# A change to a kernel

A Trainium2 kernel in raw Bass. Each change is traced through the code before it is run; then its result is given, and at the end why.

## The inputs

From the reference program:

~~~python
kernel_name = 'mk_seq_postln_d1_jaxref_r8_62df2b'
~~~

The reference program's inputs, by name, type and shape:

~~~text
L0_attn_x: float32 [2, 2048, 128]
L0_attn_Wq: float32 [4, 128, 128]
L0_attn_bq: float32 [4, 128]
L0_attn_Wk: float32 [4, 128, 128]
L0_attn_bk: float32 [4, 128]
L0_attn_Wv: float32 [4, 128, 128]
L0_attn_bv: float32 [4, 128]
L0_attn_Wo: float32 [4, 128, 128]
L0_attn_bo: float32 [4, 128]
L0_attn_ln1_s: float32 [4, 128]
L0_attn_ln1_b: float32 [4, 128]
L0_attn_W1: float32 [4, 128, 512]
L0_attn_b1: float32 [4, 512]
L0_attn_W2: float32 [4, 512, 128]
L0_attn_b2: float32 [4, 128]
L0_attn_ln2_s: float32 [4, 128]
L0_attn_ln2_b: float32 [4, 128]
L0_ffn_W_fc: float32 [512, 128]
L0_ffn_ln_w: float32 [512]
L0_ffn_ln_b: float32 [512]
L0_ffn_W_proj: float32 [128, 512]
~~~

## The kernel

This version passes the check below. Parts that the changes do not touch are left out, as marked.

~~~python
from contextlib import ExitStack
import concourse.bass as bass
from concourse import mybir
P = 128
LAYERS = 4
BATCHES = 2
SEQ = 2048
TOKENS = BATCHES * SEQ
BANK = 512
PAIR = 2 * BANK
PAIRS = TOKENS // PAIR
PAIRS_PER_BATCH = PAIRS // BATCHES
FF = 512
FT = FF // P
ROW = 128
ROWS_PER_PAIR = PAIR // ROW
ROWS = PAIRS_PER_BATCH * ROWS_PER_PAIR
JOINT_ROWS = ROWS + ROWS_PER_PAIR
STEPS = LAYERS * BATCHES
LOW = 32
ZEPS = 1e-6
BLOCK_EPS = 1e-6
OUTER_EPS = 1e-5
F32 = mybir.dt.float32
F32R = mybir.dt.float32r
I32 = mybir.dt.int32
ALU = mybir.AluOpType
ACT = mybir.ActivationFunctionType
AX = mybir.AxisListType
WQ, WK, WV, WO, W1, W2 = 0, P, 2 * P, 3 * P, 4 * P, 4 * P + FF
PAR = W2 + FF
BQ, BK, BV, BO, LN1S, LN1B = range(6)
B2, LN2S, LN2B = range(3)
NATT, NOUT = 6, 3
LAYER_COLS = PAR + NATT + NOUT + FT
QKV = 3 * P
RSQRT_STEPS = 10
FOLD_STEPS = 7
RING = 4
ORDER = [("k", 0), ("v", 0), ("q", 0), ("k", 1), ("v", 1), ("q", 1), ("f", 0), ("fold", 0), ("o", 0), ("o", 1),
         ("f", 1), ("c1", 0), ("c2", 0), ("c1", 1), None, ("v1", 0), ("r1", 0), ("r1", 1),
         ("h", 0, 0), ("h", 0, 1), ("h", 0, 2), ("h", 0, 3), ("c2", 1), ("r2", 0), ("h", 1, 0), ("v2", 1),
         ("h", 1, 1), ("h", 1, 2), ("h", 1, 3), None, None, ("r2", 1)]
assert len(ORDER) % RING == 0
OF_STEP_BEFORE = ("f", "c2", "v2", "r2")
HIDDEN = [[("h", p, j) for j in range(FT)] for p in range(PAIRS)]
TURNS = [("f2", 2), ("f2+", 2), ("cx", 0), ("cx", 1), ("f2", 3), ("f2+", 3), ("vx", 0), ("c2", 2), ("c2", 3),
         ("rx", 0), ("rx", 1), ("v2", 1)] + HIDDEN[0] + HIDDEN[1]
TURNS += [("r2", 2), ("r2", 3), ("f", 0), ("f+", 0), ("cx", 2), ("cx", 3), ("g", 0), ("vx", 1), ("g", 1), ("f", 1),
# ... lines 50 to 53 left out
LAST = [key for key in TURNS if key[0][-1] != "+"]
def build(nc, x_in, layers_in, fc_in, proj_in, ffn_ln_in, out):
    with ExitStack() as ctx:
        def sb(name, shape, dt=F32):
            return ctx.enter_context(nc.sbuf_tensor(name, shape, dt))
        def sem(name):
            return ctx.enter_context(nc.semaphore(name))
        x = sb("x", [P, TOKENS])
        xh = sb("xh", [P, TOKENS], F32R)
        xl = sb("xl", [P, TOKENS], F32R)
        y = sb("y", [P, TOKENS])
        s = y
        yc = sb("yc", [P, TOKENS])
# ... lines 67 to 80 left out
        att = sb("att", [P, NATT])
        outp = sb("outp", [P, NOUT])
        b1 = sb("b1", [P, FT])
        minus_b = sb("minus_b", [P, 2])
        b_plus = sb("b_plus", [P, 2])
        ksum = sb("ksum", [P, PAIRS_PER_BATCH])
        kvsum = sb("kvsum", [P, PAIRS_PER_BATCH])
        fold = sb("fold", [P, FOLD_STEPS])
        bias_o = sb("bias_o", [P, 1])
        vv = sb("vv", [JOINT_ROWS, ROW])
        ti = sb("ti", [JOINT_ROWS, ROW], I32)
        tf = sb("tf", [JOINT_ROWS, ROW])
        ry = sb("ry", [JOINT_ROWS, ROW])
        mu = sb("mu", [JOINT_ROWS, ROW])
        rr1 = sb("rr1", [LOW + JOINT_ROWS, ROW], F32R)
        rr2 = sb("rr2", [LOW + ROWS_PER_PAIR, 2, ROW], F32R)
        rr3 = sb("rr3", [LOW + ROWS, ROW], F32R)
# ... lines 98 to 112 left out
        tile = [ctx.enter_context(nc.psum_tensor(f"tile{n}", [P, PAIR], F32)) for n in range(RING)]
# ... lines 114 to 123 left out
        att_ready, w_hi, w_lo, w1_hi, w1_lo, w2_ready, b_ready = (
            sem(n) for n in ("att_ready", "w_hi", "w_lo", "w1_hi", "w1_lo", "w2_ready", "b_ready"))
# ... lines 126 to 129 left out
        y_ready, y_hi, y_lo, c_mm, yc_ready, sq_ready, var_mm, rsqrt, r_ready, r_mm, x_norm, x_new, x_hi, x_lo = (
            {n: sem(f"{name}_{n}") for n in names} for name, names in (
                ("y_ready", "12xz"), ("y_hi", "2"), ("y_lo", "2"), ("c_mm", "12xz"), ("yc_ready", "12xz"), ("sq_ready", "12xz"), ("var_mm", "12xz"),
                ("rsqrt", "12xzg"), ("r_ready", "12xzg"), ("r_mm", "12xz"), ("x_norm", "12xz"), ("x_new", "12"),
                ("x_hi", "12x"), ("x_lo", "12x")))
        squares_of = {"1": sq1, "2": sq2, "x": sq1, "z": sq2}
        def cols(n, p):
            return slice(n * SEQ + p * PAIR, n * SEQ + (p + 1) * PAIR)
        def ge(eng, sem, value):
            if not isinstance(value, int) or value > 0:
                eng.wait_ge(sem, value)
        def slot_of(key):
            return ORDER.index(key) % RING
        def last_slot_of(key):
            return LAST.index(key) % RING
# ... lines 145 to 169 left out
        def _(sp):
            def load_x(p):
                sp.dma_start(x[:, p * PAIR:(p + 1) * PAIR], x_in[:, p * PAIR:(p + 1) * PAIR]).then_inc(x_loaded[p], 16)
            sp.dma_start(raw[:, 0:W1], layers_in[0][:, 0:W1]).then_inc(att_in, 16)
            sp.dma_start(raw[:, PAR:], layers_in[0][:, PAR:]).then_inc(att_in, 16)
            load_x(0)
            load_x(1)
            sp.dma_start(raw[:, W1:PAR], layers_in[0][:, W1:PAR]).then_inc(w_in, 16)
            sp.dma_start(fc, fc_in).then_inc(ffn_in, 16)
            sp.dma_start(proj, proj_in).then_inc(ffn_in, 16)
            sp.dma_start(ffn_norm[:, :], ffn_ln_in).then_inc(ffn_in, 16)
            load_x(2)
            load_x(3)
            with sp.Fori(1, LAYERS) as i:
                sp.wait_ge(w2_ready, 2 * i)
                sp.dma_start(raw[:, :], layers_in[bass.ds(i, 1), :, :].rearrange("a p n -> (a p) n")).then_inc(w_in, 16)
            for n in range(BATCHES):
                sp.wait_ge(c_mm["2"], 2 * (STEPS - BATCHES + n) + 2)
                sp.dma_start(y[:, n * SEQ:(n + 1) * SEQ], x_in[:, n * SEQ:(n + 1) * SEQ]).then_inc(x_again[n], 16)
            for p in range(PAIRS):
                sp.wait_ge(x_norm["z"], p + 1)
                sp.dma_start(out[:, p * PAIR:(p + 1) * PAIR], x[:, p * PAIR:(p + 1) * PAIR]).then_inc(stored, 16)
            sp.wait_ge(stored, 16 * PAIRS)
        @block.gpsimd
        def _(pool):
            pool.memset(center[:, :].bitcast(F32), -1.0 / P).then_inc(zero_ready, 1)
            pool.memset(slide[:, :], 0.0).then_inc(zero_ready, 1)
            pool.memset(slide_ff[:, :], 0.0).then_inc(zero_ready, 1)
            pool.memset(pick[:, :, :].bitcast(F32), 0.0).then_inc(zero_ready, 1)
            pool.memset(rr1[:, :].bitcast(F32), 0.0).then_inc(const_ready, 1)
            pool.memset(rr2[:, :, :].bitcast(F32), 0.0).then_inc(const_ready, 1)
            pool.memset(rr3[:, :].bitcast(F32), 0.0).then_inc(const_ready, 1)
            pool.memset(rr4[:, :, :].bitcast(F32), 0.0).then_inc(const_ready, 1)
            pool.memset(ones[:, :], 1.0).then_inc(const_ready, 1)
            pool.memset(ones_ff[:, :], 1.0 / FF).then_inc(const_ready, 1)
            pool.wait_ge(zero_ready, 4)
            pool.affine_select(out=center[:, :], in_=center[:, :], compare_op=ALU.not_equal, fill=1.0 - 1.0 / P,
                               base=0, pattern=[[-1, P]], channel_multiplier=1).then_inc(const_ready, 1)
            pool.memset(slide[:, JOINT_ROWS - 1:JOINT_ROWS], 1.0 / P).then_inc(const_ready, 1)
            pool.memset(slide_ff[:, JOINT_ROWS - 1:JOINT_ROWS], 1.0 / FF).then_inc(const_ready, 1)
            pool.affine_select(out=pick[:, :, :], in_=pick[:, :, :], compare_op=ALU.not_equal, fill=1.0,
                               base=0, pattern=[[-1, JOINT_ROWS], [0, P]], channel_multiplier=1).then_inc(zero_ready, 1)
            pool.wait_ge(zero_ready, 5)
            pool.affine_select(out=pick[:, :, :], in_=pick[:, :, :], compare_op=ALU.not_equal, fill=1.0,
                               base=-LOW, pattern=[[-1, JOINT_ROWS], [0, P]], channel_multiplier=1).then_inc(const_ready, 1)
            for p in range(PAIRS_PER_BATCH, PAIRS):
                c = cols(p // 2, p % 2)
                pool.wait_ge(x_loaded[p], 16)
                pool.wait_ge(x_hi["2"], p)
                pool.tensor_copy(xh[:, c], x[:, c]).then_inc(x_hi["2"], 1)
                pool.wait_ge(x_hi["2"], p + 1)
                pool.wait_ge(x_lo["2"], p)
                pool.tensor_tensor(xl[:, c], x[:, c], xh[:, c].bitcast(F32), ALU.subtract).then_inc(x_lo["2"], 1)
            def low_sums(n, done):
                for p in range(PAIRS_PER_BATCH):
                    c = cols(n, p)
                    pool.wait_ge(y_hi["2"], done + p + 1)
                    pool.tensor_tensor(xl[:, c], y[:, c], xh[:, c].bitcast(F32), ALU.subtract).then_inc(y_lo["2"], 1)
            def low_parts(n, t):
                low_sums(n, 2 * (t - 1))
                for p in range(PAIRS_PER_BATCH):
                    m = PAIRS + 2 * (t - 1) + p
                    pool.wait_ge(x_hi["2"], m + 1)
                    pool.tensor_tensor(xl[:, cols(n, p)], x[:, cols(n, p)], xh[:, cols(n, p)].bitcast(F32),
                                       ALU.subtract).then_inc(x_lo["2"], 1)
            with pool.Fori(0, LAYERS - 1) as i:
                low_parts(0, 2 * i + 1)
                low_parts(1, 2 * i + 2)
            low_sums(0, 2 * (STEPS - 2))
            low_sums(1, 2 * (STEPS - 1))
            for p in range(PAIRS):
                pool.wait_ge(h_ready, 2 * FT * STEPS + p * FT + 2)
                if p >= 2:
                    pool.wait_ge(g_mm, 2 * (p - 1))
                pool.tensor_tensor(kw[:, p % 2, :], h[:, p % 2, 0:PAIR], h[:, p % 2, PAIR:2 * PAIR],
                                   ALU.add).then_inc(g_part, 1)
                for j in range(2, FT):
                    pool.wait_ge(h_ready, 2 * FT * STEPS + p * FT + j + 1)
                    pool.wait_ge(g_part, p * (FT - 1) + j - 1)
                    pool.tensor_tensor(kw[:, p % 2, :], kw[:, p % 2, :], h[:, p % 2, j * PAIR:(j + 1) * PAIR],
                                       ALU.add).then_inc(g_part, 1)
        @block.scalar
        def _(act):
            def squares(k, slot, n, p, done, reuse=None):
                act.wait_ge(c_mm[k], done + 1)
                if reuse is not None:
                    act.wait_ge(var_mm[k], reuse)
                act.activation(squares_of[k][:, p, :], tile[slot][:, :], ACT.Square).then_inc(sq_ready[k], 1)
                act.activation(yc[:, cols(n, p)], tile[slot][:, :], ACT.Copy).then_inc(yc_ready[k], 1)
            def step(t, n, layer, attend=True, left=True):
                def exps(p):
                    m = 2 * t + p
                    act.wait_ge(k_mm, m + 1)
                    act.activation(kw[:, p, :], tile[slot_of(("k", p))][:, :], ACT.Relu, bias=minus_b[:, 1:2],
                                   scale=-1.0).then_inc(k_neg, 1)
                    act.wait_ge(k_neg, m + 1)
                    act.activation(kw[:, p, :], kw[:, p, :], ACT.Exp, scale=-1.0).then_inc(k_exp, 1)
                    act.wait_ge(q_mm, m + 1)
                    act.activation(qw[:, p, :], tile[slot_of(("q", p))][:, :], ACT.Relu, bias=minus_b[:, 0:1],
                                   scale=-1.0).then_inc(q_neg, 1)
                    act.wait_ge(q_neg, m + 1)
                    act.activation(qw[:, p, :], qw[:, p, :], ACT.Exp, scale=-1.0).then_inc(q_exp, 1)
                def shares(p):
                    act.wait_ge(folded, t * FOLD_STEPS + 3)
                    act.wait_ge(q_max, 2 * t + p + 1)
                    act.activation(s[:, cols(n, p)], s[:, cols(n, p)], ACT.Ln, bias=1.0,
                                   scale=fold[:, 2:3]).then_inc(s_ln, 1)
                def shares_out(p):
                    act.wait_ge(s_ln, 2 * t + p + 1)
                    act.activation(s[:, cols(n, p)], s[:, cols(n, p)], ACT.Exp, scale=-1.0).then_inc(s_ready, 1)
                if attend:
                    act.preload_act_table_set("natural_log_exp_and_others")
# ... lines 282 to 288 left out
                def fed(p):
                    act.wait_ge(f_mm, 2 * (t - 1) + p + 1)
                    act.activation(a2[:, p, :], tile[slot_of(("f", p))][:, :], ACT.Gelu_apprx_tanh,
                                   bias=outp[:, B2:B2 + 1]).then_inc(f_ready, 1)
                def up(p, js):
                    for j in js:
                        act.wait_ge(h_mm, 2 * FT * t + p * FT + j + 1)
                        act.activation(h[:, p, j * PAIR:(j + 1) * PAIR], tile[slot_of(("h", p, j))][:, :],
                                       ACT.Gelu_apprx_tanh, bias=b1[:, j:j + 1]).then_inc(h_ready, 1)
# ... lines 298 to 324 left out
            def last_fed(p):
                m = 2 * STEPS - PAIRS + p
                act.wait_ge(f_mm, m + 1)
                act.activation(a2[:, p % 2, :], tile[last_slot_of(("f2", p))][:, :], ACT.Gelu_apprx_tanh,
                               bias=outp[:, B2:B2 + 1]).then_inc(f_ready, 1)
            def last_squares(k, p):
                first = 2 * STEPS - PAIRS if k == "2" else 0
                reuse = {"2": None, "x": 1 if p >= 2 else None, "z": p - 1 if p >= 2 else None}[k]
                squares(k, last_slot_of((f"c{k}", p)), p // 2, p % 2, first + p, reuse)
# ... lines 334 to 342 left out
            def hidden_squares(p):
                q = p % 2
                if p >= 2:
                    act.wait_ge(s_sum, (p - 1) * (FT - 1))
                    act.wait_ge(g_mm, 2 * (p - 1))
                for j, square in enumerate((a1, qw, kk, a2)):
                    act.wait_ge(h_ready, 2 * FT * STEPS + p * FT + j + 1)
                    act.activation(square[:, q, :], h[:, q, j * PAIR:(j + 1) * PAIR], ACT.Square).then_inc(g_sq, 1)
            def projected(p):
                act.wait_ge(f_mm, 2 * STEPS + p + 1)
                act.activation(yc[:, cols(p // 2, p % 2)], tile[last_slot_of(("f", p))][:, :], ACT.Copy).then_inc(p_out, 1)
            last_fed(2)
            last_squares("x", 0)
# ... lines 356 to 375 left out
            projected(3)
            last_squares("z", 3)
        @block.vector
        def _(dve):
            def rsqrt_of(k, call, src, rows, high, low, eps, variance=None):
                base = call * RSQRT_STEPS
                v, i, f, r = (z[0:rows, :] for z in (vv, ti, tf, ry))
                if variance is None:
                    dve.tensor_scalar(v, src, eps, None, ALU.add).then_inc(rsqrt[k], 1)
                else:
                    variance(rsqrt[k])
                dve.wait_ge(rsqrt[k], base + 1)
                dve.tensor_scalar(i, v.bitcast(I32), 1, None, ALU.logical_shift_right).then_inc(rsqrt[k], 1)
                dve.wait_ge(rsqrt[k], base + 2)
                dve.tensor_scalar(r.bitcast(I32), i, -1.0, float(0x5F3759DF), ALU.mult, ALU.add).then_inc(rsqrt[k], 1)
                dve.wait_ge(rsqrt[k], base + 3)
                dve.tensor_tensor(f, r, r, ALU.mult).then_inc(rsqrt[k], 1)
                dve.wait_ge(rsqrt[k], base + 4)
                dve.scalar_tensor_tensor(f, f, -0.5, v, ALU.mult, ALU.mult).then_inc(rsqrt[k], 1)
                dve.wait_ge(rsqrt[k], base + 5)
                dve.scalar_tensor_tensor(r, f, 1.5, r, ALU.add, ALU.mult).then_inc(rsqrt[k], 1)
                dve.wait_ge(rsqrt[k], base + 6)
                dve.tensor_tensor(f, r, r, ALU.mult).then_inc(rsqrt[k], 1)
                dve.wait_ge(rsqrt[k], base + 7)
                dve.tensor_tensor(f, f, v, ALU.mult).then_inc(rsqrt[k], 1)
                dve.wait_ge(rsqrt[k], base + 8)
                dve.scalar_tensor_tensor(f, f, -10.0 / 3, f, ALU.add, ALU.mult).then_inc(rsqrt[k], 1)
                dve.wait_ge(rsqrt[k], base + 9)
                dve.scalar_tensor_tensor(r, f, 5.0, r, ALU.add, ALU.mult).then_inc(rsqrt[k], 1)
                dve.wait_ge(rsqrt[k], base + RSQRT_STEPS)
                dve.tensor_scalar(high, r, 0.375, None, ALU.mult).then_inc(r_ready[k], 1)
                dve.wait_ge(r_ready[k], 2 * call + 1)
                dve.scalar_tensor_tensor(low, r, 0.375, high.bitcast(F32), ALU.mult, ALU.subtract).then_inc(r_ready[k], 1)
            def normed(k, slot, n, p, done, scale, shift):
                c = cols(n, p)
                dve.wait_ge(r_mm[k], done + 1)
                dve.wait_ge(yc_ready[k], done + 1)
                dve.scalar_tensor_tensor(x[:, c], yc[:, c], scale, tile[slot][:, :], ALU.mult,
                                         ALU.mult).then_inc(x_norm[k], 1)
                dve.wait_ge(x_norm[k], done + 1)
                if shift is not None:
                    dve.tensor_scalar(x[:, c], x[:, c], shift, None, ALU.add).then_inc(x_new[k], 1)
                    dve.wait_ge(x_new[k], done + 1)
            def split_sum(n, p, done):
                dve.wait_ge(y_ready["2"], done + 1)
                dve.tensor_copy(xh[:, cols(n, p)], y[:, cols(n, p)]).then_inc(y_hi["2"], 1)
            def split_high(k, n, p):
                dve.tensor_copy(xh[:, cols(n, p)], x[:, cols(n, p)]).then_inc(x_hi[k], 1)
            def split_low(k, n, p, done):
                dve.wait_ge(x_hi[k], done + 1)
                dve.tensor_tensor(xl[:, cols(n, p)], x[:, cols(n, p)], xh[:, cols(n, p)].bitcast(F32),
                                  ALU.subtract).then_inc(x_lo[k], 1)
            def take_attention(layer):
                if isinstance(layer, int):
                    dve.wait_ge(att_in, 32)
                else:
                    dve.wait_ge(w_in, 16 * (layer + 1))
                dve.tensor_copy(wh[:, 0:QKV], raw[:, 0:QKV]).then_inc(w_hi, 1)
                dve.tensor_copy(att[:, :], raw[:, PAR:PAR + NATT]).then_inc(att_ready, 1)
                dve.tensor_copy(wo[:, :], raw[:, WO:WO + P]).then_inc(att_ready, 1)
                dve.wait_ge(w_hi, layer + 1)
                dve.tensor_tensor(wl[:, 0:QKV], raw[:, 0:QKV], wh[:, 0:QKV].bitcast(F32), ALU.subtract).then_inc(w_lo, 1)
                dve.wait_ge(att_ready, 2 * layer + 2)
                dve.tensor_scalar(minus_b[:, :], att[:, BQ:BK + 1], -1.0, None, ALU.mult).then_inc(b_ready, 1)
                dve.tensor_scalar(b_plus[:, :], att[:, BQ:BK + 1], 1.0, None, ALU.add).then_inc(b_ready, 1)
                dve.wait_ge(b_ready, 2 * (layer + 1))
            def take_up(layer):
                dve.wait_ge(w_in, 16 * (layer + 1))
                dve.tensor_copy(wh[:, QKV:], raw[:, W1:W1 + FF]).then_inc(w1_hi, 1)
                dve.wait_ge(w1_hi, layer + 1)
                dve.tensor_tensor(wl[:, QKV:], raw[:, W1:W1 + FF], wh[:, QKV:].bitcast(F32), ALU.subtract).then_inc(w1_lo, 1)
                dve.tensor_copy(b1[:, :], raw[:, PAR + NATT + NOUT:LAYER_COLS]).then_inc(w1_lo, 1)
            def take_down(layer):
                dve.tensor_copy(w2[:, :], raw[:, W2:W2 + FF]).then_inc(w2_ready, 1)
                dve.tensor_copy(outp[:, :], raw[:, PAR + NATT:PAR + NATT + NOUT]).then_inc(w2_ready, 1)
                dve.wait_ge(w2_ready, 2 * (layer + 1))
            def weight_means():
                dve.wait_ge(ffn_in, 48)
                for n, w in enumerate((fc, proj)):
                    dve.tensor_reduce(gam[:, n, 0:1], w, AX.X, ALU.add, apply_absolute_value=True).then_inc(gam_step, 1)
            def ternary():
                dve.wait_ge(gam_mm, 1)
                sums_of_w = tile[slot_of(("c2", 0))]
                for n, (w, z) in enumerate(((fc, tfc), (proj, pw))):
                    base = 5 * n
                    dve.tensor_scalar(gam[:, n, 1:2], sums_of_w[:, n:n + 1], 1.0 / (P * FF), 1e-6, ALU.mult,
                                      ALU.add).then_inc(tern_step, 1)
                    dve.wait_ge(tern_step, base + 1)
                    dve.tensor_scalar(gam[:, n, 2:3], gam[:, n, 1:2], 0.5, None, ALU.mult).then_inc(tern_step, 1)
                    dve.tensor_scalar(gam[:, n, 3:4], gam[:, n, 1:2], -0.5, None, ALU.mult).then_inc(tern_step, 1)
                    dve.wait_ge(tern_step, base + 3)
                    dve.tensor_scalar(tern, w, gam[:, n, 3:4], None, ALU.is_lt).then_inc(tern_step, 1)
                    dve.wait_ge(tern_step, base + 4)
                    dve.scalar_tensor_tensor(z[:, :], w, gam[:, n, 2:3], tern, ALU.is_gt, ALU.subtract).then_inc(tern_step, 1)
                    dve.wait_ge(tern_step, base + 5)
            def scaled_projection():
                dve.wait_ge(cb_mm, 1)
                dve.tensor_copy(cb[:, :], tile[slot_of(("f", 1))][:, 0:1]).then_inc(gam_step, 1)
                for j in range(FT):
                    dve.tensor_scalar(pw[:, j * P:(j + 1) * P], pw[:, j * P:(j + 1) * P], ffn_norm[:, j:j + 1], None,
                                      ALU.mult).then_inc(gam_step, 1)
                dve.wait_ge(gam_step, 3 + FT)
            def centered_projection():
                dve.wait_ge(pw_mm, 1)
                for j in range(FT):
                    dve.tensor_tensor(pw[:, j * P:(j + 1) * P], pw[:, j * P:(j + 1) * P], tile[slot_of(("v2", 1))][:, 0:P],
                                      ALU.subtract).then_inc(gam_step, 1)
            def step(t, n, layer, attend=True, left=True, next_layer=None, last=False):
                def sums(p):
                    m = 2 * t + p
                    k_tile, v_tile, q_tile = (tile[slot_of((z, p))] for z in "kvq")
                    dve.wait_ge(k_exp, m + 1)
                    dve.tensor_scalar(kw[:, p, :], kw[:, p, :], -1.0, 1.0, ALU.add, ALU.add).then_inc(k_round, 1)
                    dve.wait_ge(k_round, m + 1)
                    dve.scalar_tensor_tensor(kk[:, p, :], k_tile[:, :], b_plus[:, 1:2], kw[:, p, :], ALU.add,
                                             ALU.max, accum_out=ksum[:, p:p + 1]).then_inc(k_ready, 1)
                    dve.wait_ge(k_ready, m + 1)
                    dve.wait_ge(v_mm, m + 1)
                    dve.scalar_tensor_tensor(kk[:, p, :], v_tile[:, :], att[:, BV:BV + 1], kk[:, p, :], ALU.add,
                                             ALU.mult, accum_out=kvsum[:, p:p + 1]).then_inc(kv_ready, 1)
                    dve.wait_ge(q_exp, m + 1)
                    dve.tensor_scalar(qw[:, p, :], qw[:, p, :], -1.0, 1.0, ALU.add, ALU.add).then_inc(q_round, 1)
                    dve.wait_ge(q_round, m + 1)
                    dve.scalar_tensor_tensor(s[:, cols(n, p)], q_tile[:, :], b_plus[:, 0:1], qw[:, p, :], ALU.add,
                                             ALU.max).then_inc(q_max, 1)
                def fold_kv():
                    base = t * FOLD_STEPS
                    col = [fold[:, c:c + 1] for c in range(FOLD_STEPS)]
                    dve.wait_ge(kv_ready, 2 * t + 2)
                    dve.tensor_tensor(col[0], ksum[:, 0:1], ksum[:, 1:2], ALU.add).then_inc(folded, 1)
                    dve.tensor_tensor(col[1], kvsum[:, 0:1], kvsum[:, 1:2], ALU.add).then_inc(folded, 1)
                    dve.wait_ge(folded, base + 2)
                    dve.tensor_scalar(col[2], col[0], 1.0 / ZEPS, None, ALU.mult).then_inc(folded, 1)
                    dve.tensor_scalar(col[3], col[0], 2.0 ** -30, None, ALU.max).then_inc(folded, 1)
                    dve.wait_ge(folded, base + 4)
                    dve.reciprocal(col[4], col[3]).then_inc(folded, 1)
                    dve.wait_ge(folded, base + 5)
                    dve.tensor_tensor(col[5], col[1], col[4], ALU.mult).then_inc(folded, 1)
                    dve.wait_ge(folded, base + 6)
                    dve.tensor_scalar(wo_kv[:, :], wo[:, :], col[5], -1.0, ALU.mult, ALU.mult).then_inc(folded, 1)
                    dve.wait_ge(fold_mm, t + 1)
                    dve.tensor_tensor(bias_o[:, :], tile[slot_of(("fold", 0))][:, 0:1], att[:, BO:BO + 1],
                                      ALU.add).then_inc(bias_ready, 1)
                b = 1 - n
                if attend:
                    sums(0)
                    sums(1)
                    fold_kv()
                    if n == 0:
                        take_up(layer)
                def second_sum(p):
                    dve.wait_ge(f_ready, 2 * (t - 1) + p + 1)
                    dve.tensor_tensor(y[:, cols(b, p)], a2[:, p, :], x[:, cols(b, p)], ALU.add).then_inc(y_ready["2"], 1)
                    split_sum(b, p, 2 * (t - 1) + p)
                def second_rsqrt():
                    dve.wait_ge(var_mm["2"], t)
                    rsqrt_of("2", t - 1, tile[slot_of(("v2", 1))][0:ROWS_PER_PAIR, 0:ROW], ROWS_PER_PAIR,
                             rr2[0:ROWS_PER_PAIR, 1, :], rr2[LOW:LOW + ROWS_PER_PAIR, 1, :], BLOCK_EPS)
                def second_norm(p):
                    normed("2", slot_of(("r2", p)), b, p, 2 * (t - 1) + p, outp[:, LN2S:LN2S + 1], outp[:, LN2B:LN2B + 1])
                    if not last:
                        split_high("2", b, p)
                def first_norm(p, at, width, turn):
                    m = 3 * t + turn
                    c = slice(n * SEQ + p * PAIR + at, n * SEQ + p * PAIR + at + width)
                    dve.wait_ge(r_mm["1"], 2 * t + p + 1)
                    dve.wait_ge(yc_ready["1"], 2 * t + p + 1)
                    dve.scalar_tensor_tensor(x[:, c], yc[:, c], att[:, LN1S:LN1S + 1], tile[slot_of(("r1", p))][:, at:at + width],
                                             ALU.mult, ALU.mult).then_inc(x_norm["1"], 1)
                    dve.wait_ge(x_norm["1"], m + 1)
                    dve.tensor_scalar(x[:, c], x[:, c], att[:, LN1B:LN1B + 1], None, ALU.add).then_inc(x_new["1"], 1)
                    dve.wait_ge(x_new["1"], m + 1)
                    dve.tensor_copy(xh[:, c], x[:, c]).then_inc(x_hi["1"], 1)
                    dve.wait_ge(x_hi["1"], m + 1)
                    dve.tensor_tensor(xl[:, c], x[:, c], xh[:, c].bitcast(F32), ALU.subtract).then_inc(x_lo["1"], 1)
                if not left:
                    weight_means()
                if left:
                    second_sum(0)
                if attend:
                    for p in range(2):
                        dve.wait_ge(o_ready, 2 * t + p + 1)
                        dve.tensor_tensor(y[:, cols(n, p)], a1[:, p, :], x[:, cols(n, p)], ALU.add).then_inc(y_ready["1"], 1)
                if not left:
                    ternary()
# ... lines 561 to 574 left out
                        take_attention(next_layer)
                    second_rsqrt()
                    second_norm(1)
                else:
                    centered_projection()
                if attend and n == 0:
                    take_down(layer)
            take_attention(0)
            for p in range(PAIRS_PER_BATCH):
                dve.wait_ge(x_loaded[p], 16)
                split_high("2", 0, p)
                split_low("2", 0, p, p)
            step(0, 0, 0, left=False)
            with dve.Fori(0, LAYERS - 1) as i:
                step(2 * i + 1, 1, i, next_layer=i + 1)
                step(2 * i + 2, 0, i + 1)
            step(STEPS - 1, 1, LAYERS - 1, last=True)
            def last_sum(p):
                c = cols(p // 2, p % 2)
                dve.wait_ge(f_ready, 2 * STEPS - PAIRS + p + 1)
                dve.tensor_tensor(y[:, c], a2[:, p % 2, :], x[:, c], ALU.add).then_inc(y_ready["2"], 1)
                split_sum(p // 2, p % 2, 2 * STEPS - PAIRS + p)
            def outer_sum(p):
                c = cols(p // 2, p % 2)
                if p % 2 == 0:
                    dve.wait_ge(x_again[p // 2], 16)
                dve.wait_ge(x_new["2"], 2 * STEPS - PAIRS + p + 1)
                dve.tensor_tensor(y[:, c], y[:, c], x[:, c], ALU.add).then_inc(y_ready["x"], 1)
            def rsqrt_rows(k, b, call, eps):
                dve.wait_ge(var_mm[k], call + 1)
                rr = (rr1, rr3)[b]
                rsqrt_of(k, call, tile[last_slot_of((f"v{k}", b))][0:ROWS, 0:ROW], ROWS, rr[0:ROWS, :],
                         rr[LOW:LOW + ROWS, :], eps)
            def last_second(p):
                normed("2", last_slot_of(("r2", p)), p // 2, p % 2, 2 * STEPS - PAIRS + p, outp[:, LN2S:LN2S + 1],
                       outp[:, LN2B:LN2B + 1])
            def outer(p):
                normed("x", last_slot_of(("rx", p)), p // 2, p % 2, p, 1.0, None)
                split_high("x", p // 2, p % 2)
                split_low("x", p // 2, p % 2, p)
            def last_rsqrt(p):
                dve.wait_ge(var_mm["z"], p + 1)
                if p >= 2:
                    dve.wait_ge(r_mm["z"], p - 1)
                rsqrt_of("z", p, tile[last_slot_of(("vz", p))][0:ROWS_PER_PAIR, 0:ROW], ROWS_PER_PAIR,
                         rr4[0:ROWS_PER_PAIR, p % 2, :], rr4[LOW:LOW + ROWS_PER_PAIR, p % 2, :], OUTER_EPS)
            def last_norm(p):
                normed("z", last_slot_of(("rz", p)), p // 2, p % 2, p, 1.0, None)
            def square_sum(p):
                for j, square in enumerate((qw, kk, a2)):
                    m = p * (FT - 1) + j
                    dve.wait_ge(g_sq, p * FT + j + 2)
                    if j > 0:
                        dve.wait_ge(s_sum, m)
                    dve.tensor_tensor(a1[:, p % 2, :], a1[:, p % 2, :], square[:, p % 2, :], ALU.add).then_inc(s_sum, 1)
            def hidden_rsqrt(p):
                dve.wait_ge(g_mm, 2 * (p + 1))
                g = tile[last_slot_of(("g", p))][0:ROWS_PER_PAIR, :]
                m, v = mu[0:ROWS_PER_PAIR, :], vv[0:ROWS_PER_PAIR, :]
                def variance(done):
                    dve.tensor_copy(m, g[:, 0:ROW]).then_inc(moment, 1)
                    dve.tensor_scalar(v, g[:, BANK:BANK + ROW], OUTER_EPS, None, ALU.add).then_inc(moment, 1)
                    dve.wait_ge(moment, 3 * p + 2)
                    dve.tensor_tensor(m, m, m, ALU.mult).then_inc(moment, 1)
                    dve.wait_ge(moment, 3 * p + 3)
                    dve.tensor_tensor(v, v, m, ALU.subtract).then_inc(done, 1)
                rsqrt_of("g", p, None, ROWS_PER_PAIR, rr2[0:ROWS_PER_PAIR, p % 2, :],
                         rr2[LOW:LOW + ROWS_PER_PAIR, p % 2, :], OUTER_EPS, variance)
            def fed_forward(p):
                c = cols(p // 2, p % 2)
                dve.wait_ge(rf_mm, p + 1)
                dve.wait_ge(p_out, p + 1)
                dve.tensor_tensor(yc[:, c], yc[:, c], tile[last_slot_of(("rf", p))][:, :], ALU.mult).then_inc(y_step, 1)
                dve.wait_ge(y_step, p + 1)
                dve.scalar_tensor_tensor(y[:, c], yc[:, c], cb[:, 0:1], x[:, c], ALU.add, ALU.add).then_inc(y_ready["z"], 1)
            outer_sum(0)
            outer_sum(1)
# ... lines 652 to 685 left out
        def _(pe):
            def halves(slot):
                return [(tile[slot][:, c * BANK:(c + 1) * BANK], c * BANK) for c in range(PAIR // BANK)]
            def part(n, p, at):
                return slice(n * SEQ + p * PAIR + at, n * SEQ + p * PAIR + at + BANK)
# ... lines 691 to 702 left out
            def mean_rows(dst, weights, rows, src, row0, first, last):
                for r in range(ROWS_PER_PAIR):
                    at = JOINT_ROWS - 1 - row0 - r
                    mm = pe.matmul(dst, weights[:, at:at + rows], src[:, r * ROW:(r + 1) * ROW],
                                   start=first and r == 0, stop=last and r == ROWS_PER_PAIR - 1)
                return mm
            def spread(slot, rr, rows, row0):
                for r in range(ROWS_PER_PAIR):
                    mm = pe.matmul(tile[slot][:, r * ROW:(r + 1) * ROW], pick[0:LOW + rows, row0 + r, :], rr,
                                   start=True, stop=True)
                return mm
            def weight_sums(slot):
                pe.wait_ge(const_ready, 10)
                pe.wait_ge(gam_step, 2)
                for n in range(2):
                    mm = pe.matmul(tile[slot][:, n:n + 1], ones[:, :], gam[:, n, 0:1], start=True, stop=True)
                mm.then_inc(gam_mm, 1)
            def projected_ln_b(slot):
                pe.wait_ge(tern_step, 10)
                for j in range(FT):
                    mm = pe.matmul(tile[slot][:, 0:1], pw[:, j * P:(j + 1) * P], ffn_norm[:, FT + j:FT + j + 1],
                                   start=(j == 0), stop=(j == FT - 1))
                mm.then_inc(cb_mm, 1)
            def projection_means(slot):
                pe.wait_ge(gam_step, 3 + FT)
                for j in range(FT):
                    mm = pe.matmul(tile[slot][:, 0:P], ones_ff[:, :], pw[:, j * P:(j + 1) * P], start=(j == 0),
                                   stop=(j == FT - 1))
                mm.then_inc(pw_mm, 1)
            def step(t, n, layer, attend=True, left=True):
                def absent(key):
                    return key is None or not (left if key[0] in OF_STEP_BEFORE else attend)
                def free(key):
# ... lines 736 to 739 left out
                    if at < 0 and earlier[0] == "r2":
                        pe.wait_ge(x_hi["2"], 2 * t + earlier[1] + 1)
                    elif at < 0 and earlier[0] == "v2":
                        pass
# ... lines 744 to 748 left out
                def product(slots, w0s, p, done, hi, lo):
                    for half in range(PAIR // BANK):
                        for slot, w0 in zip(slots, w0s):
                            dst, at = halves(slot)[half]
                            c = part(n, p, at)
                            pe.wait_ge(*hi(half))
                            pe.matmul(dst, wh[:, w0:w0 + P], xh[:, c], start=True, stop=False)
                            pe.matmul(dst, wl[:, w0:w0 + P], xh[:, c], start=False, stop=False)
                            pe.wait_ge(*lo(half))
                            mm = pe.matmul(dst, wh[:, w0:w0 + P], xl[:, c], start=False, stop=True)
                            if half == 1:
                                mm.then_inc(done, 1)
                def qkv(p):
                    for name, w0, done in (("k", WK, k_mm), ("v", WV, v_mm), ("q", WQ, q_mm)):
                        product([free((name, p))], [w0], p, done, lambda half: (x_hi["2"], 2 * t + p + 1),
                                lambda half: (x_lo["2"], 2 * t + p + 1))
                def up(p, js):
                    pe.wait_ge(w1_lo, 2 * layer + 2)
                    product([free(("h", p, j)) for j in js], [QKV + j * P for j in js], p, h_mm,
                            lambda half: (x_hi["1"], 3 * t + (half + 1 if p == 0 else 3)),
                            lambda half: (x_lo["1"], 3 * t + (half + 1 if p == 0 else 3)))
                def down(p, half):
                    if half == 0:
                        free(("f", p))
# ... lines 773 to 798 left out
                def second_variance():
                    slot = free(("v2", 1))
                    pe.wait_ge(sq_ready["2"], 2 * (t - 1) + 2)
                    mean_rows(tile[slot][0:ROWS_PER_PAIR, 0:ROW], slide, ROWS_PER_PAIR, sq2[:, 1, :], 0,
                              True, True).then_inc(var_mm["2"], 1)
                def first_rstd(p):
                    slot = free(("r1", p))
                    pe.wait_ge(r_ready["1"], 2 * (t + 1))
                    spread(slot, rr1[:, :], JOINT_ROWS, p * ROWS_PER_PAIR).then_inc(r_mm["1"], 1)
                def second_rstd(p):
                    slot = free(("r2", p))
                    if p == 0:
                        pe.wait_ge(r_ready["1"], 2 * (t + 1))
                        mm = spread(slot, rr1[:, :], JOINT_ROWS, ROWS)
                    else:
                        pe.wait_ge(r_ready["2"], 2 * t)
                        mm = spread(slot, rr2[:, 1, :], ROWS_PER_PAIR, 0)
                    mm.then_inc(r_mm["2"], 1)
                def first_centered(p):
                    centered("1", free(("c1", p)), n, p, 2 * t + p + 1)
                def second_centered(p):
                    centered("2", free(("c2", p)), 1 - n, p, 2 * (t - 1) + p + 1)
# ... lines 821 to 929 left out
            def freed(slot, key):
                at = LAST.index(key) - RING
                if at >= 0:
                    pe.wait_ge(*last_reader(LAST[at]))
                    return
                while ORDER[at] is None:
                    at -= RING
                pe.wait_ge(*reader(STEPS - 1, ORDER[at]))
            for key in TURNS:
                last(key)
def kernel(**inputs):
# ... lines 941 to 944 left out
    at = lambda n: g["L0_attn_" + n]
# ... lines 946 to 959 left out
    args = [nc.dram_tensor(n, v.shape, mybir.dt.from_np(v.dtype), kind="ExternalInput").ap() for n, v in arrays.items()]
    out = nc.dram_tensor("out_t", (P, TOKENS), F32, kind="ExternalOutput").ap()
# ... lines 962 to 965 left out
~~~

## The check

Each version is built for the chip and then run in the instruction-level simulator with its race detector on. The run must end, and the outputs must be finite and agree with the reference within bounds. A version can fail by a data race, a semaphore race, a deadlock, NaN or inf, wrong values, a read of memory that it has not written, or a refusal by the build. The simulator fills memory that was never written with NaN and refuses most reads of bytes that still belong to an earlier tile.

## Change 1, to the kernel above

~~~diff
--- before.py
+++ after.py
@@ -34,13 +34,13 @@
 NATT, NOUT = 6, 3
 LAYER_COLS = PAR + NATT + NOUT + FT
 QKV = 3 * P
-RSQRT_STEPS = 10
+RSQRT_STEPS = 9
 FOLD_STEPS = 7
 RING = 4
 ORDER = [("k", 0), ("v", 0), ("q", 0), ("k", 1), ("v", 1), ("q", 1), ("f", 0), ("fold", 0), ("o", 0), ("o", 1),
          ("f", 1), ("c1", 0), ("c2", 0), ("c1", 1), None, ("v1", 0), ("r1", 0), ("r1", 1),
-         ("h", 0, 0), ("h", 0, 1), ("h", 0, 2), ("h", 0, 3), ("c2", 1), ("r2", 0), ("h", 1, 0), ("v2", 1),
-         ("h", 1, 1), ("h", 1, 2), ("h", 1, 3), None, None, ("r2", 1)]
+         ("h", 0, 0), ("h", 0, 1), ("h", 0, 2), None, ("h", 0, 3), ("c2", 1), ("r2", 0), ("h", 1, 0), ("v2", 1),
+         ("h", 1, 1), ("h", 1, 2), ("h", 1, 3), None, ("r2", 1)]
 assert len(ORDER) % RING == 0
 OF_STEP_BEFORE = ("f", "c2", "v2", "r2")
 HIDDEN = [[("h", p, j) for j in range(FT)] for p in range(PAIRS)]
@@ -88,7 +88,6 @@
         fold = sb("fold", [P, FOLD_STEPS])
         bias_o = sb("bias_o", [P, 1])
         vv = sb("vv", [JOINT_ROWS, ROW])
-        ti = sb("ti", [JOINT_ROWS, ROW], I32)
         tf = sb("tf", [JOINT_ROWS, ROW])
         ry = sb("ry", [JOINT_ROWS, ROW])
         mu = sb("mu", [JOINT_ROWS, ROW])
@@ -228,8 +227,7 @@
             def low_parts(n, t):
                 low_sums(n, 2 * (t - 1))
                 for p in range(PAIRS_PER_BATCH):
-                    m = PAIRS + 2 * (t - 1) + p
-                    pool.wait_ge(x_hi["2"], m + 1)
+                    pool.wait_ge(x_new["2"], 2 * (t - 1) + p + 1)
                     pool.tensor_tensor(xl[:, cols(n, p)], x[:, cols(n, p)], xh[:, cols(n, p)].bitcast(F32),
                                        ALU.subtract).then_inc(x_lo["2"], 1)
             with pool.Fori(0, LAYERS - 1) as i:
@@ -379,52 +377,47 @@
         def _(dve):
             def rsqrt_of(k, call, src, rows, high, low, eps, variance=None):
                 base = call * RSQRT_STEPS
-                v, i, f, r = (z[0:rows, :] for z in (vv, ti, tf, ry))
+                v, f, r = (z[0:rows, :] for z in (vv, tf, ry))
                 if variance is None:
                     dve.tensor_scalar(v, src, eps, None, ALU.add).then_inc(rsqrt[k], 1)
                 else:
                     variance(rsqrt[k])
                 dve.wait_ge(rsqrt[k], base + 1)
-                dve.tensor_scalar(i, v.bitcast(I32), 1, None, ALU.logical_shift_right).then_inc(rsqrt[k], 1)
+                dve.tensor_scalar(r.bitcast(I32), v.bitcast(I32), -0.5, float(0x5F3759DF), ALU.mult,
+                                  ALU.add).then_inc(rsqrt[k], 1)
                 dve.wait_ge(rsqrt[k], base + 2)
-                dve.tensor_scalar(r.bitcast(I32), i, -1.0, float(0x5F3759DF), ALU.mult, ALU.add).then_inc(rsqrt[k], 1)
+                dve.tensor_tensor(f, r, r, ALU.mult).then_inc(rsqrt[k], 1)
                 dve.wait_ge(rsqrt[k], base + 3)
+                dve.scalar_tensor_tensor(f, f, -0.5, v, ALU.mult, ALU.mult).then_inc(rsqrt[k], 1)
+                dve.wait_ge(rsqrt[k], base + 4)
+                dve.scalar_tensor_tensor(r, f, 1.5, r, ALU.add, ALU.mult).then_inc(rsqrt[k], 1)
+                dve.wait_ge(rsqrt[k], base + 5)
                 dve.tensor_tensor(f, r, r, ALU.mult).then_inc(rsqrt[k], 1)
-                dve.wait_ge(rsqrt[k], base + 4)
-                dve.scalar_tensor_tensor(f, f, -0.5, v, ALU.mult, ALU.mult).then_inc(rsqrt[k], 1)
-                dve.wait_ge(rsqrt[k], base + 5)
-                dve.scalar_tensor_tensor(r, f, 1.5, r, ALU.add, ALU.mult).then_inc(rsqrt[k], 1)
                 dve.wait_ge(rsqrt[k], base + 6)
-                dve.tensor_tensor(f, r, r, ALU.mult).then_inc(rsqrt[k], 1)
+                dve.tensor_tensor(f, f, v, ALU.mult).then_inc(rsqrt[k], 1)
                 dve.wait_ge(rsqrt[k], base + 7)
-                dve.tensor_tensor(f, f, v, ALU.mult).then_inc(rsqrt[k], 1)
+                dve.scalar_tensor_tensor(f, f, -10.0 / 3, f, ALU.add, ALU.mult).then_inc(rsqrt[k], 1)
                 dve.wait_ge(rsqrt[k], base + 8)
-                dve.scalar_tensor_tensor(f, f, -10.0 / 3, f, ALU.add, ALU.mult).then_inc(rsqrt[k], 1)
-                dve.wait_ge(rsqrt[k], base + 9)
                 dve.scalar_tensor_tensor(r, f, 5.0, r, ALU.add, ALU.mult).then_inc(rsqrt[k], 1)
                 dve.wait_ge(rsqrt[k], base + RSQRT_STEPS)
                 dve.tensor_scalar(high, r, 0.375, None, ALU.mult).then_inc(r_ready[k], 1)
                 dve.wait_ge(r_ready[k], 2 * call + 1)
                 dve.scalar_tensor_tensor(low, r, 0.375, high.bitcast(F32), ALU.mult, ALU.subtract).then_inc(r_ready[k], 1)
-            def normed(k, slot, n, p, done, scale, shift):
-                c = cols(n, p)
-                dve.wait_ge(r_mm[k], done + 1)
-                dve.wait_ge(yc_ready[k], done + 1)
-                dve.scalar_tensor_tensor(x[:, c], yc[:, c], scale, tile[slot][:, :], ALU.mult,
-                                         ALU.mult).then_inc(x_norm[k], 1)
+            def normed(k, c, rstd, pairs, done, scale, shift=None, parts=None):
+                dve.wait_ge(r_mm[k], pairs)
+                dve.wait_ge(yc_ready[k], pairs)
+                dve.scalar_tensor_tensor(x[:, c], yc[:, c], scale, rstd, ALU.mult, ALU.mult).then_inc(x_norm[k], 1)
                 dve.wait_ge(x_norm[k], done + 1)
+                if parts is not None:
+                    dve.tensor_scalar(xh[:, c], x[:, c], 0.0 if shift is None else shift, None, ALU.add).then_inc(x_hi[k], 1)
+                    dve.wait_ge(x_hi[k], parts + 1)
                 if shift is not None:
                     dve.tensor_scalar(x[:, c], x[:, c], shift, None, ALU.add).then_inc(x_new[k], 1)
-                    dve.wait_ge(x_new[k], done + 1)
             def split_sum(n, p, done):
                 dve.wait_ge(y_ready["2"], done + 1)
                 dve.tensor_copy(xh[:, cols(n, p)], y[:, cols(n, p)]).then_inc(y_hi["2"], 1)
-            def split_high(k, n, p):
-                dve.tensor_copy(xh[:, cols(n, p)], x[:, cols(n, p)]).then_inc(x_hi[k], 1)
-            def split_low(k, n, p, done):
-                dve.wait_ge(x_hi[k], done + 1)
-                dve.tensor_tensor(xl[:, cols(n, p)], x[:, cols(n, p)], xh[:, cols(n, p)].bitcast(F32),
-                                  ALU.subtract).then_inc(x_lo[k], 1)
+            def split_low(k, c):
+                dve.tensor_tensor(xl[:, c], x[:, c], xh[:, c].bitcast(F32), ALU.subtract).then_inc(x_lo[k], 1)
             def take_attention(layer):
                 if isinstance(layer, int):
                     dve.wait_ge(att_in, 32)
@@ -481,9 +474,9 @@
                     dve.tensor_tensor(pw[:, j * P:(j + 1) * P], pw[:, j * P:(j + 1) * P], tile[slot_of(("v2", 1))][:, 0:P],
                                       ALU.subtract).then_inc(gam_step, 1)
             def step(t, n, layer, attend=True, left=True, next_layer=None, last=False):
-                def sums(p):
+                def keys(p):
                     m = 2 * t + p
-                    k_tile, v_tile, q_tile = (tile[slot_of((z, p))] for z in "kvq")
+                    k_tile, v_tile = (tile[slot_of((z, p))] for z in "kv")
                     dve.wait_ge(k_exp, m + 1)
                     dve.tensor_scalar(kw[:, p, :], kw[:, p, :], -1.0, 1.0, ALU.add, ALU.add).then_inc(k_round, 1)
                     dve.wait_ge(k_round, m + 1)
@@ -493,6 +486,9 @@
                     dve.wait_ge(v_mm, m + 1)
                     dve.scalar_tensor_tensor(kk[:, p, :], v_tile[:, :], att[:, BV:BV + 1], kk[:, p, :], ALU.add,
                                              ALU.mult, accum_out=kvsum[:, p:p + 1]).then_inc(kv_ready, 1)
+                def queries(p):
+                    m = 2 * t + p
+                    q_tile = tile[slot_of(("q", p))]
                     dve.wait_ge(q_exp, m + 1)
                     dve.tensor_scalar(qw[:, p, :], qw[:, p, :], -1.0, 1.0, ALU.add, ALU.add).then_inc(q_round, 1)
                     dve.wait_ge(q_round, m + 1)
@@ -513,14 +509,18 @@
                     dve.tensor_tensor(col[5], col[1], col[4], ALU.mult).then_inc(folded, 1)
                     dve.wait_ge(folded, base + 6)
                     dve.tensor_scalar(wo_kv[:, :], wo[:, :], col[5], -1.0, ALU.mult, ALU.mult).then_inc(folded, 1)
+                def constant_part():
                     dve.wait_ge(fold_mm, t + 1)
                     dve.tensor_tensor(bias_o[:, :], tile[slot_of(("fold", 0))][:, 0:1], att[:, BO:BO + 1],
                                       ALU.add).then_inc(bias_ready, 1)
                 b = 1 - n
                 if attend:
-                    sums(0)
-                    sums(1)
+                    keys(0)
+                    queries(0)
+                    keys(1)
                     fold_kv()
+                    queries(1)
+                    constant_part()
                     if n == 0:
                         take_up(layer)
                 def second_sum(p):
@@ -532,22 +532,16 @@
                     rsqrt_of("2", t - 1, tile[slot_of(("v2", 1))][0:ROWS_PER_PAIR, 0:ROW], ROWS_PER_PAIR,
                              rr2[0:ROWS_PER_PAIR, 1, :], rr2[LOW:LOW + ROWS_PER_PAIR, 1, :], BLOCK_EPS)
                 def second_norm(p):
-                    normed("2", slot_of(("r2", p)), b, p, 2 * (t - 1) + p, outp[:, LN2S:LN2S + 1], outp[:, LN2B:LN2B + 1])
-                    if not last:
-                        split_high("2", b, p)
+                    m = 2 * (t - 1) + p
+                    normed("2", cols(b, p), tile[slot_of(("r2", p))][:, :], m + 1, m, outp[:, LN2S:LN2S + 1],
+                           outp[:, LN2B:LN2B + 1], None if last else PAIRS + m)
                 def first_norm(p, at, width, turn):
                     m = 3 * t + turn
                     c = slice(n * SEQ + p * PAIR + at, n * SEQ + p * PAIR + at + width)
-                    dve.wait_ge(r_mm["1"], 2 * t + p + 1)
-                    dve.wait_ge(yc_ready["1"], 2 * t + p + 1)
-                    dve.scalar_tensor_tensor(x[:, c], yc[:, c], att[:, LN1S:LN1S + 1], tile[slot_of(("r1", p))][:, at:at + width],
-                                             ALU.mult, ALU.mult).then_inc(x_norm["1"], 1)
-                    dve.wait_ge(x_norm["1"], m + 1)
-                    dve.tensor_scalar(x[:, c], x[:, c], att[:, LN1B:LN1B + 1], None, ALU.add).then_inc(x_new["1"], 1)
+                    normed("1", c, tile[slot_of(("r1", p))][:, at:at + width], 2 * t + p + 1, m, att[:, LN1S:LN1S + 1],
+                           att[:, LN1B:LN1B + 1], m)
                     dve.wait_ge(x_new["1"], m + 1)
-                    dve.tensor_copy(xh[:, c], x[:, c]).then_inc(x_hi["1"], 1)
-                    dve.wait_ge(x_hi["1"], m + 1)
-                    dve.tensor_tensor(xl[:, c], x[:, c], xh[:, c].bitcast(F32), ALU.subtract).then_inc(x_lo["1"], 1)
+                    split_low("1", c)
                 if not left:
                     weight_means()
                 if left:
@@ -578,12 +572,15 @@
                 else:
                     centered_projection()
                 if attend and n == 0:
+                    if left:
+                        dve.wait_ge(x_new["2"], 2 * t)
                     take_down(layer)
             take_attention(0)
             for p in range(PAIRS_PER_BATCH):
                 dve.wait_ge(x_loaded[p], 16)
-                split_high("2", 0, p)
-                split_low("2", 0, p, p)
+                dve.tensor_copy(xh[:, cols(0, p)], x[:, cols(0, p)]).then_inc(x_hi["2"], 1)
+                dve.wait_ge(x_hi["2"], p + 1)
+                split_low("2", cols(0, p))
             step(0, 0, 0, left=False)
             with dve.Fori(0, LAYERS - 1) as i:
                 step(2 * i + 1, 1, i, next_layer=i + 1)
@@ -606,12 +603,13 @@
                 rsqrt_of(k, call, tile[last_slot_of((f"v{k}", b))][0:ROWS, 0:ROW], ROWS, rr[0:ROWS, :],
                          rr[LOW:LOW + ROWS, :], eps)
             def last_second(p):
-                normed("2", last_slot_of(("r2", p)), p // 2, p % 2, 2 * STEPS - PAIRS + p, outp[:, LN2S:LN2S + 1],
+                m = 2 * STEPS - PAIRS + p
+                normed("2", cols(p // 2, p % 2), tile[last_slot_of(("r2", p))][:, :], m + 1, m, outp[:, LN2S:LN2S + 1],
                        outp[:, LN2B:LN2B + 1])
             def outer(p):
-                normed("x", last_slot_of(("rx", p)), p // 2, p % 2, p, 1.0, None)
-                split_high("x", p // 2, p % 2)
-                split_low("x", p // 2, p % 2, p)
+                c = cols(p // 2, p % 2)
+                normed("x", c, tile[last_slot_of(("rx", p))][:, :], p + 1, p, 1.0, parts=p)
+                split_low("x", c)
             def last_rsqrt(p):
                 dve.wait_ge(var_mm["z"], p + 1)
                 if p >= 2:
@@ -619,7 +617,7 @@
                 rsqrt_of("z", p, tile[last_slot_of(("vz", p))][0:ROWS_PER_PAIR, 0:ROW], ROWS_PER_PAIR,
                          rr4[0:ROWS_PER_PAIR, p % 2, :], rr4[LOW:LOW + ROWS_PER_PAIR, p % 2, :], OUTER_EPS)
             def last_norm(p):
-                normed("z", last_slot_of(("rz", p)), p // 2, p % 2, p, 1.0, None)
+                normed("z", cols(p // 2, p % 2), tile[last_slot_of(("rz", p))][:, :], p + 1, p, 1.0)
             def square_sum(p):
                 for j, square in enumerate((qw, kk, a2)):
                     m = p * (FT - 1) + j
@@ -754,6 +752,9 @@
                             pe.wait_ge(*hi(half))
                             pe.matmul(dst, wh[:, w0:w0 + P], xh[:, c], start=True, stop=False)
                             pe.matmul(dst, wl[:, w0:w0 + P], xh[:, c], start=False, stop=False)
+                        for slot, w0 in zip(slots, w0s):
+                            dst, at = halves(slot)[half]
+                            c = part(n, p, at)
                             pe.wait_ge(*lo(half))
                             mm = pe.matmul(dst, wh[:, w0:w0 + P], xl[:, c], start=False, stop=True)
                             if half == 1:
~~~

### Trace

1. The diff, in order.
- `RSQRT_STEPS` 10 to 9; semaphores `rsqrt[k]`.
- `ORDER`: a `None` goes in after `("h",0,2)` and one goes out near the end, so PSUM slots of later keys move.
- `ti` removed.
- Pool `low_parts` waits on `x_new["2"]` in place of `x_hi["2"]`.
- `rsqrt_of`: shift plus multiply become one operation on `ry`.
- `normed`: new arguments; writes `xh` before the shifted `x`, and loses its final wait. `split_high` removed, `split_low` loses its wait.
- `sums` splits into `keys` and `queries`; `fold_kv` gives up `constant_part`; order changed.
- `second_norm`, `first_norm`, `last_second`, `outer`, `last_norm` call the new `normed`.
- A wait on `x_new["2"]` before `take_down`; start-up split written inline.
- `product` gets two inner loops.

2. The rsqrt count. Increments: v, r, f, f, r, f, f, f, r, which is nine. The waits are `base + 1` to `base + 8`, then `base + RSQRT_STEPS` = base+9. Call 0 ends at 9, call 1 starts with base 9. The `variance` form also increments once. Each wait names the increment just before it.

3. Is the new seed legal and close? `v.bitcast(I32)` times -0.5 plus 0x5F3759DF. The Trainium skill says the Vector engine converts integers to fp32 and immediates are fp32. For v=1.0 the bits are 1065353216; the product is -532676608, the sum about 1064786400, rounded by at most some tens of units. Against 2^23 per binade that is about 1e-5 relative, swallowed by the two refinements. The second is the cubic one, unchanged. The operands are the same dtypes as in the replaced multiply-add. `ti` has no printed reader left.

4. Can `r` be overwritten early, with one stage fewer? The previous call's `low` reads `r`. Where a norm stands between calls, its r_mm wait follows PE's r_ready wait, so `low` is complete. Closed for those calls.

5. ORDER by index: r1_0 16, r1_1 17, h00 18, h01 19, h02 20, None 21, h03 22, c2_1 23, r2_0 24, h10 25, v2_1 26, h11 27, h12 28, h13 29, None 30, r2_1 31. The total is 32, so the assert holds. Slots: h00 2, h01 3, h02 0, h03 2, c2_1 3, r2_0 0, h10 1, v2_1 2, h11 3, h12 0, h13 1, r2_1 3. The relative sequence of keys is unchanged, so PE's program order still agrees with it.

6. Does h03 sharing slot 2 with h00 deadlock? `product([free(...) for j in js], ...)` calls `free` for all js first. If one call held j=0 and j=3, PE would wait for h_ready of h00 before computing it. The calls of `up` are left out. With groups such as (0,1,2),(3) or (0,1),(2,3) h03 only waits for the Gelu of h00, already computed. The old slot of h03 was r1_1's, so one group of four would have waited for the norm of pair 1, against the purpose of the `half + 1` waits of pair 0. No printed line shows the failure; the residue stays.

7. Across the step boundary: k0 (slot 0) now follows h12, v0 (slot 1) follows h13, q0 (slot 2) follows v2_1, k1 (slot 3) follows r2_1. For v2 `free` does `pass`. Is q0 safe? `second_rstd(1)` in the step before waits `r_ready["2"]`, which comes after DVE has read the variance tile, and PE is in order. At t=1, r2_1 was absent in step 0, so slot 3 held h11; k0 has waited for h12's h_ready, later than h11's on ACT. The projection means in v2_1's slot had the same `pass` with v0, earlier than q0; whatever left-out wait serves v0 precedes q0 too, if it is not tied to a slot.

8. `freed` in the last phase: at=-4..-1 gives h12, h13, None then index 26 v2_1, and r2_1. Slots 0,1,2,3 match. Closed.

9. Counts in `normed("2")`. At t=1, p=0: m=0, x_norm wait 1, parts=4, x_hi wait 5. Start-up gives x_hi 2 from DVE and 2 from Pool, so 5 is this increment. PE of step 1 needed 3 and 4 earlier, so Pool's are complete. At t=6, p=1: m=11, x_hi 16, x_new 12. At t=7 parts is None, x_new 13 and 14; `last_second` for p=2,3 gives 15 and 16; `outer_sum(p)` waits 13 to 16. The counts agree.

10. Does Pool read stale `x` or `xh`? `x_new["2"] >= 2 * (t - 1) + p + 1` is m+1. The x_new operation is issued after `dve.wait_ge(x_hi[k], parts + 1)`, so both buffers are final. Waiting on x_hi would have raced with the in-place shift; that wait has been moved.

11. Who reads shifted `x` on DVE with the final wait gone? `y = a1 + x` in the next step waits o_ready, behind q_mm, behind x_lo["2"] of that pair, which Pool posts after x_new. `outer_sum` waits explicitly. `first_norm` keeps `dve.wait_ge(x_new["1"], m + 1)` before `split_low`. In "x" no shift exists, and x_norm and x_hi are both waited before `split_low("x", c)`. In "z" the x_norm wait stays, and SP stores on it.

12. Is `outp` overwritten while the shift reads it? `take_down` runs at n=0; t=2 has m=2,3, so x_new reaches 4 = 2t, the value waited. t=6 gives 12. For t=0, `left` is False and no second norm ran. `att` is protected by the x_new["1"] wait.

13. `xh` from `tensor_scalar` with add: same rounding to float32r as the copy, from the fp32 sum; `xl` is formed from the stored `x`. PE's old reads of `xh` ended before r_mm. PE's waits on x_hi as the release of r2 tiles stay sound, because x_norm was waited before.

14. Attention order: keys(0), queries(0), keys(1), fold_kv, queries(1), constant_part. `fold_kv` needs kv_ready 2t+2, given by keys(1). q1 on PE needs slot 1 from v0 (kv_ready of keys(0)). ACT's `shares` needs folded+3 and q_max; neither depends on fold_mm. `constant_part` waits fold_mm, which needs wo_kv, already issued. No cycle.

15. `product`: first loop opens one group per bank, second closes it with start=False. Slots in a call lie in different banks, so no first matmul clears another group's bits. With (0,1,2) the slots are 2,3,0. `then_inc(done)` fires once per slot in js order, matching ACT's h_mm counts.

16. Weighing. Every printed new access has its line; the riskiest is Pool's read of `x` after the late shift, closed by `pool.wait_ge(x_new["2"], 2 * (t - 1) + p + 1)`. The remaining doubt is the unseen grouping of `up(0, ...)`, which would deadlock only for h00 and h03 in one call. The forecast is a pass.

Verdict before the run: it passes the check (chance of passing: 84 in 100).

### Result

The version passed the check.

## Why change 1 passed

A near version failed with a data race:

~~~text
RaceCondition: Single-core race (core 0)
WRITE(outp) without proper synchronization with prior op READ(outp) which is DVE instruction #218, but this WRITE is only synchronized with DVE instructions through #217.
Prior Instruction I-1255 : DVE TensorScalarPtr wait:S[x_hi_2]>=R[DVE_tmp_1252] out=[dt.float32@x_set+3072:[[4096, 128], [1, 1024]]] in=[dt.float32@x_set+3072:[[4096, 128], [1, 1024]], dt.float32@outp_set+2:[[3, 128], [1, 1]]] op0=AluOpType.add reverse0=False op1=AluOpType.bypass reverse1=False apply_transpose=False is_tensor_scalar_addr=False is_scalar_tensor_tensor=False is_tensor_tensor_scan=False negate_second_output=False  update:S[x_new_2]++1
[cut]
~~~

From that version to this one (the hunks that bear on the fault; 3 others are left out):

~~~diff
--- before.py
+++ after.py
@@ -577,4 +573,6 @@
                     centered_projection()
                 if attend and n == 0:
+                    if left:
+                        dve.wait_ge(x_new["2"], 2 * t)
                     take_down(layer)
             take_attention(0)
~~~

The easiest break is the `outp` buffer. `normed` no longer waits after `dve.tensor_scalar(x[:, c], x[:, c], shift, None, ALU.add).then_inc(x_new[k], 1)`, so the second norm's shift, which reads `outp[:, LN2B:LN2B + 1]`, can still be in flight when `take_down(layer)` overwrites `outp`. In this version `dve.wait_ge(x_new["2"], 2 * t)` stands before it. In the step with n == 0 the two pairs have m = 2t-2 and 2t-1, so the second shift raises `x_new["2"]` to exactly 2t.

The near version lacked that wait. Its message names the pair: a WRITE of `outp` against DVE instruction #218, a read of `outp_set+2` (LN2B is 2) with output at `x_set+3072`. That is 2048 + 1024, pair 1 of batch 1, the batch b while n is 0. The write was synchronized only through #217, and #218 is the one that updates `x_new_2`. In the kernel before the change, `dve.wait_ge(x_new[k], done + 1)`, which change 1 removes, protected this.

The deciding rule comes from the message: a write on the Vector engine after a read on the same engine is not made safe by issue order. The Trainium skill, in "VectorE: DVE Perf Modes", states the like only for a same-engine read after a write, and does not speak of this direction. The other moved reads have their own waits, such as Pool's `x_new["2"]` wait before it subtracts.

On a chip. No chip run of this version is shown, and a pass in the simulator leaves that open.

The trace in hindsight. The forecast was right. Step 12 decided it: it asked the `outp` question and its values recount, 4 at t=2 and 12 at t=6. Steps 9 to 11 close the other late shift readers; `x_hi["2"]` 5 and 16 and `x_new["2"]` 13 to 16 recount. The ORDER slots in step 5 are right too. Step 4 leans on a norm "between calls", whose order is partly left out. Steps 6 and 7 rest on left-out calls of `up` and lines of `free`. The pass settles both of these for the simulator: no deadlock over h00 and h03, no race on q0's slot. Step 16 ranks Pool's read of `x` as riskiest; the near run shows the `outp` overwrite was at least as exposed.

To carry over. When a wait after an in-place Vector operation is removed, list every operand that operation reads, parameter tiles included, and find for each later writer, on the same engine too, a wait or an explicit drain that shows that operation complete.
